# A change to a kernel

A Trainium2 kernel in raw Bass. Each change is traced through the code before it is run; then its result is given, and at the end why.

## The inputs

From the reference program:

~~~python
kernel_name = 'mk_xattn_ffn_d1_seqx_r8_32c9e2'
~~~

The reference program's inputs, by name, type and shape:

~~~text
x: float32 [8, 256, 128]
ctx_1024: float32 [8, 64, 128]
L0_xattn_Wq: float32 [128, 128]
L0_xattn_bq: float32 [128]
L0_xattn_Wk: float32 [128, 128]
L0_xattn_bk: float32 [128]
L0_xattn_Wv: float32 [128, 128]
L0_xattn_bv: float32 [128]
L0_xattn_Wo: float32 [128, 128]
L0_xattn_bo: float32 [128]
L0_ffn_norm1_w: float32 [128]
L0_ffn_norm2_w: float32 [128]
L0_ffn_Wq: float32 [128, 128]
L0_ffn_Wdkv: float32 [64, 128]
L0_ffn_Wuk: float32 [128, 64]
L0_ffn_Wuv: float32 [128, 64]
L0_ffn_Wo: float32 [128, 128]
L0_ffn_ln_g: float32 [64]
L0_ffn_ln_b: float32 [64]
L0_ffn_gate_w: float32 [4, 128]
L0_ffn_gate_b: float32 [4]
L0_ffn_W1: float32 [4, 512, 128]
L0_ffn_b1: float32 [4, 512]
L0_ffn_W2: float32 [4, 128, 512]
L0_ffn_b2: float32 [4, 128]
~~~

## The kernel

This version passes the check below. Parts that the changes do not touch are left out, as marked.

~~~python
from contextlib import ExitStack
import concourse.bass as bass
import numpy as np
from concourse import mybir
F32 = mybir.dt.float32
F16 = mybir.dt.float16
BF16 = mybir.dt.bfloat16
I32 = mybir.dt.int32
ALU = mybir.AluOpType
ACT = mybir.ActivationFunctionType
AX_X = mybir.AxisListType.X
P = 128
B, T, D = 8, 256, 128
S = 64
TT = T // P
NT = B * TT
PAIRS = B // 2
LN_EPS, RMS_EPS = 1e-5, 1e-6
TOPK = 11
WARM = 8
GAIN = 64.0
LOWEST = -3.0e38
WKT, WVT, WQB, WO, BKV, CTX, BO = 0, 128, 256, 385, 513, 515, 1027
PACK1 = BO + D
H, DH, L = 16, 8, 64
SCALE = float(DH) ** -0.5
SROWS = 4 * DH + 1
RING = 4
CHUNK = 2 * (T + P)
UNITS = H // 2
MAXU = 3 * H // 4
WQ, WQR, WDKV, WOF, N1, N2, ROPE = 0, 128, 256, 320, 448, 449, 450
WUK, WUKR, WUV, LNG, LNB = 962, 1090, 1218, 1346, 1347
PACK2 = 1348
E, HID = 4, 512
HK = HID // P
REGION = TT * B + 1
SLOTS = NT + E - 1
RING3 = 4
ROW = 2 * D + 1
NOWHERE = 2 * NT * P
W1, TOKEN, B1, W2 = 0, 2048, 2065, 2081
PACK3 = W2
GATE, N2ROW, GB, RANK, EDGE, SLOT, SLOTP, B2 = 0, 512, 640, 644, 648, 712, 731, 750
PACK4 = B2 + E * D
def build(nc, x, pack1, dft_x, dft_k, inv, pack2, pack3, pack4, sorted_rows, out):
    with ExitStack() as ctx:
        def sb(name, shape, dt=F32):
            return ctx.enter_context(nc.sbuf_tensor(name, shape, dt))
        def sem(name):
            return ctx.enter_context(nc.semaphore(name))
        PS = ctx.enter_context(nc.psum_tensor("PS", [P, 8, 512], F32))
        X = sb("X", [P, NT, D])
        XB = sb("XB", [P, NT, D])
        XN = sb("XN", [P, NT, D])
        w1 = sb("w1", [P, PACK1])
        fx = sb("fx", [P, TT, T])
        fk = sb("fk", [P, T])
        iv = sb("iv", [P, TT, T])
        bst = sb("bst", [P, NT, 6])
        mv = sb("mv", [P, NT, 2])
        rstd = sb("rstd", [P, NT, 2])
        half = sb("half", [P, 2 * NT])
        bkv = sb("bkv", [P, 2, P])
        mn = sb("mn", [P, 257])
        biasbc = sb("biasbc", [P, 257])
        kqv = sb("kqv", [P, PAIRS, 257])
        kb = sb("kb", [P, PAIRS, 2])
        flat = sb("flat", [P, T])
        kd = sb("kd", [P, 4, 512])
        prod = sb("prod", [P, 4, 512])
        cross = sb("cross", [P, 2, PAIRS, 2])
        mean = sb("mean", [B, T])
        top = sb("top", [B, 24])
        work = sb("work", [B, 2, T])
# ... lines 76 to 78 left out
        def tiles(a, par, g):
            return a[:].rearrange("p (g a c h) d -> p g c a (h d)", a=2, c=2, h=TT)[:, g, par]
# ... lines 81 to 107 left out
        probs = sb("probs", [P, RING, CHUNK])
        avs = sb("avs", [P, 2 * T])
        rec = sb("rec", [P // 2, 2 * T])
        attnT = sb("attnT", [P, T])
        EX = [PS[:, 2 * n:2 * n + 2, :].rearrange("p a b -> p (a b)") for n in range(2)]
        AV = PS[:, 6, :]
        def blocks(a, first):
            return bass.AP(a.tensor, a.offset + first, [list(a.ap[0]), [P * H // 2, 2 * TT], [P + DH, H // 2], [1, DH]])
        MISC = PS[:, 7, :]
        def tile_of(a, b, t=0, n=1):
            return a[:].rearrange("p n d -> p (n d)")[:, bass.ds(b * T + t * P, n * P)]
# ... lines 119 to 128 left out
        sqe = sb("sqe", [P, TT])
        rr = sb("rr", [P, TT])
        dot = sb("dot", [P, TT, E, D], BF16)
        logit = sb("logit", [P, TT, E])
        lead = sb("lead", [P, TT, 1])
        tied = sb("tied", [P, TT, E])
        hit = sb("hit", [P, TT, E], BF16)
        cum = sb("cum", [P, E], BF16)
        place = sb("place", [P, TT, E])
# ... lines 138 to 156 left out
        def view(*shape):
            nonlocal used
            n = int(np.prod(shape))
            used += n
            names = "abc"[:len(shape)]
            dims = {c: m for c, m in zip(names, shape)}
            return late[:, used - n:used].rearrange(f"p ({' '.join(names)}) -> p {' '.join(names)}", **dims)
# ... lines 164 to 166 left out
        w3_in, w3_ok, w4_in, w4_ok, blank_ok = (sem(n) for n in ("w3_in", "w3_ok", "w4_in", "w4_ok", "blank_ok"))
        ssq_ok, sqe_ok, rr_ok, xs_ok, rows_ok, logit_ok, choice, hit_ok, place_pe, place_ok, pos_ok, cum_ok = (
            sem(n) for n in ("ssq_ok", "sqe_ok", "rr_ok", "xs_ok", "rows_ok", "logit_ok", "choice", "hit_ok",
                             "place_pe", "place_ok", "pos_ok", "cum_ok"))
        sent, pad_in = [sem("sent0"), sem("sent1")], sem("pad_in")
        total_pe, table, slots_ok = sem("total_pe"), sem("table"), sem("slots_ok")
# ... lines 173 to 188 left out
        sc_pe, exp_ok, mask_ok, av_pe = sem("sc_pe"), sem("exp_ok"), sem("mask_ok"), sem("av_pe")
        rec_ok, attn_ok, fin_pe, x2_ok, vst_ok = (sem(n) for n in (
            "rec_ok", "attn_ok", "fin_pe", "x2_ok", "vst_ok"))
        av_sb, nbias_ok = sem("av_sb"), sem("nbias_ok")
        x_in = [sem(f"x_in{c}") for c in range(4)]
        w1_in, fx_in, fk_in, iv_in = sem("w1_in"), sem("fx_in"), sem("fk_in"), sem("iv_in")
# ... lines 195 to 204 left out
        def table_of(eng, table, first, n, most):
            return nc.values_load_multi_w_load_instructions(
                table[0:1, bass.ds(first, n)], engines=[eng.engine], min_val=0, max_val=most,
                skip_runtime_bounds_check_because="the table's entries are made from counts of tokens")[1]
        def hidden_tile(c):
            return w3[:, W1:W1 + E * HID].rearrange("p (e c k) -> p e c k", e=E, c=HK)[:, :, c]
        def by_expert(a):
            return a[:].rearrange("p (e k) -> p e k", e=E)
        def group(q, ahead):
            return RING3 + ahead if not isinstance(q, int) or q == 0 else SLOTS % RING3
        def later(s, n):
            return not isinstance(s, int) or s + n < SLOTS
        def has(b):
            return not isinstance(b, int) or 0 <= b < B
        def steps(eng, first, last):
            for i in range(first, 2):
                yield i, i % 2
            with eng.Fori(1, 3) as pair:
                yield 2 * pair, 0
                yield 2 * pair + 1, 1
            for i in range(6, last + 1):
                yield i, i % 2
        def slots(eng):
            for k in range(RING3):
                yield 0, k
            with eng.Fori(1, SLOTS // RING3) as q:
                for k in range(RING3):
                    yield q, k
            for k in range(SLOTS % RING3):
                yield SLOTS // RING3, k
        def early(i):
            return isinstance(i, int) and i < 0
        def wait(eng, s, value):
            if not isinstance(value, int) or value > 0:
                eng.wait_ge(s, value)
        def rows_due(i, u, par):
            if u == 7 and has(i - 1) and has(i + 1):
                yield i - 1, 1 - par
            if isinstance(i, int) and i == B and u < 2:
                yield B - 2 + u, u
        def due(i, u, par, unit, last_but_one, last):
            if u == unit and has(i) and has(i - 2):
                yield i - 2, par
            if isinstance(i, int):
                for b, at in ((B - 2, last_but_one), (B - 1, last)):
                    if (i, u) == at:
                        yield b, b % 2
        def settle(eng, b):
            if not isinstance(b, int):
                eng.sem_inc(settled, 1)
        def stack(sp, b, par):
            wait(sp, sc_pe, UNITS * (b - 1))
            settle(sp, b)
            for n, done, dst in ((0, q_ok, qs), (1, k_ok, ks)):
                sp.wait_ge(done, b + 1)
                settle(sp, b)
                for c in range(4):
                    part = c // 2 if n == 0 else c % 2
                    sp.dma_start(dst[DH * c:DH * c + DH, par, :, :], parts[:, n, part, :]).then_inc(stack_in, 16)
        def m_row(sp, b, par, half):
            sp.wait_ge(m_neg, 2 * b + half + 1)
            settle(sp, b)
            wait(sp, sc_pe, UNITS * (b - 1))
            settle(sp, b)
            sp.dma_start(qs[4 * DH:SROWS, par, 8 * half:8 * half + 8, :], mneg[:, half, :]).then_inc(m_in[half], 16)
        def pad(eng, half):
            eng.wait_ge(slots_ok, 1)
            for at in table_of(eng, pad_at, half * E // 2, E // 2, (REGION * E - 1) * P):
                eng.dma_start(sorted_rows[bass.ds(at, P)], blank[:]).then_inc(pad_in, 16)
        @block.sync
        def _(sp):
# ... lines 276 to 287 left out
            for n in range(E - 1):
                at = (REGION * E + n) * P
                sp.dma_start(sorted_rows[at:at + P], blank[:]).then_inc(pad_in, 16)
            for i, par in steps(sp, -2, 8):
                if has(i + 1):
# ... lines 293 to 302 left out
            for q, k in slots(sp):
                s = RING3 * q + k
                at = sp.value_load(slot_row[0:1, bass.ds(s, 1)], min_val=0, max_val=(REGION * E + E - 2) * P)
                if not isinstance(q, int) or q:
                    sp.wait_ge(yT_pe, s - RING3 + 1)
                    sp.wait_ge(res_ok, s - RING3 + 1)
                    sp.wait_ge(where_ok, s - RING3 + 1)
                sp.dma_start(srt[:, k, :], sorted_rows[bass.ds(at, P)]).then_inc(srt_in[k], 16)
            for n in range(2):
                sp.wait_ge(put[n], 16 * ((SLOTS + 1 - n) // 2))
        def negate(act, b, half):
            act.wait_ge(m_pe, 2 * b + half + 1)
            wait(act, m_in[half], 16 * b)
            act.activation(mneg[:, half, :], MISC[0:H // 2, 0:T], ACT.Copy, scale=-1.0).then_inc(m_neg, 1)
        def high_half(act, b, n, total, high):
            act.wait_ge(total, b + 1)
            wait(act, stack_in, 128 * b)
            act.activation(parts[:, n, 0, :], qk[:], ACT.Copy).then_inc(high, 1)
        def scaled(act, b):
            act.wait_ge(nbias_ok, b + 1)
            wait(act, prep_pe, 6 * b - 5)
            settle(act, b)
            for t in range(TT):
                act.activation(hs[:, t, :], tile_of(X, b, t), ACT.Identity, bias=nbias[:, 1, t:t + 1],
                               scale=ars[:, 1, t:t + 1]).then_inc(hs_ok, 1)
# ... lines 328 to 347 left out
        def _(act):
# ... lines 349 to 371 left out
            for i, par in steps(act, -2, B):
                for u in range(UNITS):
# ... lines 374 to 379 left out
                    for b, n in due(i, u, par, 0, (B, 0), (B, 2)):
                        act.wait_ge(rr_ok, b + 1)
                        wait(act, sent[n], 16 * (b - n))
                        settle(act, b)
                        for t in range(TT):
                            act.activation(rows[:, n, t, 0:D], tile_of(XN, b, t), ACT.Copy,
                                           scale=rr[:, t:t + 1]).then_inc(rows_ok, 1)
                    if u == 1 and has(i):
                        negate(act, i, 1)
                    if u == 1 and has(i - 1):
                        b = i - 1
                        act.wait_ge(av_pe, UNITS * (b + 1))
                        wait(act, attn_ok, 4 * b)
                        act.activation(avs[:], AV, ACT.Copy).then_inc(av_sb, 1)
                    if u == 7 and early(i) and not has(i + 1):
                        scaled(act, i + 3)
# ... lines 396 to 417 left out
            def high_features(s, par):
                act.wait_ge(yT_pe, s + 1)
                wait(act, hid_pe, 2 * s - 2)
                act.activation(yh[:, par, :], PS[:, 0, 0:P], ACT.Copy).then_inc(yh_ok, 1)
            def relus(s, par, at):
                act.wait_ge(hid_pe, 2 * s + 1)
                wait(act, out_pe, s - 1)
                settle(act, s)
                for c in range(HK // 2):
                    act.activation(hT3[:, par, c], PS[:, 1 + 2 * par, P * c:P * c + P], ACT.Relu,
                                   bias=w3[:, B1:B1 + E * HK][:, bass.ds(at, HK)][:, c:c + 1]).then_inc(relu_ok[0], 1)
            act.wait_ge(slots_ok, 4)
            columns = table_of(act, slot_h, 0, 1, HK * (E - 1))
# ... lines 431 to 441 left out
        def mask(pool, n, u):
            p = probs[:, u % RING, :]
            pool.wait_ge(exp_ok, n + 1)
            settle(pool, n)
            for blocks in (p[:, 0:2 * T].rearrange("p (h q) -> p h q", h=2)[:, :, 0:P],
                           p[:, 2 * T:CHUNK].rearrange("p (h q) -> p h q", h=2)):
                pool.affine_select(out=blocks, in_=blocks, compare_op=ALU.is_ge, fill=0.0, base=0,
                                   pattern=[[0, 2], [1, P]], channel_multiplier=-1).then_inc(mask_ok, 1)
        @block.gpsimd
        def _(pool):
# ... lines 452 to 467 left out
            for c in range(4):
                pool.wait_ge(stats_b, 4 * (c + 1))
                pool.tensor_scalar(rstd[:, 4 * c:4 * c + 4, 0:1], mv[:, 4 * c:4 * c + 4, 1:2], 1e-5, None,
                                   ALU.add).then_inc(var_eps, 1)
                pool.wait_ge(var_eps, c + 1)
                pool.tensor_tensor(rstd[:, 4 * c:4 * c + 4, 1:2], rstd[:, 4 * c:4 * c + 4, 0:1],
                                   half[:, 0:4].rearrange("p (a b) -> p a b", b=1), ALU.pow).then_inc(rstd_ok, 1)
            pool.wait_ge(w1_in, 16)
            for c in range(4):
                pool.wait_ge(x_in[c], 16)
                for t in range(4 * c, 4 * c + 4):
                    pool.tensor_tensor(XB[:, t, :], X[:, t, :], w1[:, BO:BO + D], ALU.add).then_inc(xb_ok, 1)
            pool.memset(tri[:], 1.0).then_inc(w4_ok, 1)
            pool.memset(onesb[:], 1.0).then_inc(w4_ok, 1)
# ... lines 482 to 490 left out
            pool.tensor_scalar(w3[:, W1:W1 + E * HID], w3[:, W1:W1 + E * HID], w2[:, N2:N2 + 1], GAIN,
                               ALU.mult, ALU.mult).then_inc(w3_ok, 1)
            pool.tensor_scalar(w3[:, B1:B1 + E * HK], w3[:, B1:B1 + E * HK], GAIN, None, ALU.mult).then_inc(w3_ok, 1)
            pool.wait_ge(w4_in, 16)
            gate = w4[:, GATE:GATE + E * D].rearrange("p (e d) -> p e d", e=E)
            pool.tensor_tensor(gate, gate, w4[:, N2ROW:N2ROW + D].rearrange("p (e d) -> p e d", e=1).broadcast_to(
                [P, E, D]), ALU.mult).then_inc(w4_ok, 1)
            for c in range(HK):
                pool.wait_ge(w1_halves, HK + c)
                pool.tensor_tensor(by_expert(w1l[c]), hidden_tile(c), by_expert(w1h[c]), ALU.subtract).then_inc(
                    w1_halves, 1)
            for i, par in steps(pool, -2, B):
                for u in range(UNITS):
                    if has(i):
                        mask(pool, UNITS * i + u, u)
                    if (u == 0 and has(i + 2) and not (early(i) and has(i + 1))) or (u == 3 and early(i) and not has(i + 1)):
# ... lines 507 to 510 left out
                        settle(pool, b)
                        pool.tensor_scalar(aeps[:, 0, :], amv[:, :, 1], LN_EPS, None, ALU.add).then_inc(a_eps, 1)
                        pool.tensor_scalar(aeps[:, 1, :], amv[:, :, 1], 1.0 + RMS_EPS, LN_EPS * RMS_EPS,
                                           ALU.mult, ALU.add).then_inc(a_eps, 1)
                        pool.wait_ge(a_eps, 2 * b + 2)
                        pool.tensor_tensor(ars[:], aeps[:], half[:, 0:2 * TT].rearrange("p (a b) -> p a b", b=TT),
                                           ALU.pow).then_inc(a_rstd, 1)
                    if u == 4 and has(i + 2):
# ... lines 519 to 521 left out
                        settle(pool, b)
                        pool.tensor_scalar(leps[:], lmv[:, :, 1], LN_EPS, None, ALU.add).then_inc(l_eps, 1)
                        pool.wait_ge(l_eps, b + 1)
                        pool.tensor_tensor(lrs[:], leps[:], half[:, 0:TT], ALU.pow).then_inc(l_rstd, 1)
                    if u == (1 if not has(i) else 6 if not has(i + 1) else 7) and has(i - 1):
                        b, n = i - 1, 1 - par
                        pool.wait_ge(ssq_ok, TT * b + TT)
                        wait(pool, rr_ok, b)
                        settle(pool, b)
                        pool.tensor_scalar(sqe[:], ssq[:], 1.0 / D, RMS_EPS, ALU.mult, ALU.add).then_inc(sqe_ok, 1)
                        pool.wait_ge(sqe_ok, b + 1)
                        wait(pool, sent[n], 16 * (b - n))
                        settle(pool, b)
                        pool.tensor_tensor(rr[:], sqe[:], half[:, 0:TT], ALU.pow).then_inc(rr_ok, 1)
                    for b, n in rows_due(i, u, par):
                        for t in range(TT):
                            pool.tensor_tensor(rows[:, n, t, D:2 * D], tile_of(X, b, t), tile_of(XN, b, t),
                                               ALU.add).then_inc(xs_ok, 1)
                        pool.tensor_copy(rows[:, n, :, 2 * D], w3[:, bass.ds(TT * b + TOKEN, TT)]).then_inc(xs_ok, 1)
                    for b, n in due(i, u, par, 6, (B, 0), (B, 2)):
# ... lines 542 to 549 left out
            def residual(q, k):
                s = RING3 * q + k
                at = pool.value_load(slot_b[0:1, bass.ds(s, 1)], min_val=0, max_val=D * (E - 1))
                pool.wait_ge(srt_in[k], 16 * (q + 1))
                wait(pool, fin_ok, s - RING3 + 1)
                settle(pool, s)
                pool.tensor_tensor(res[:, k, :], srt[:, k, D:2 * D], w4[:, B2:B2 + E * D][:, bass.ds(at, D)],
                                   ALU.add).then_inc(res_ok, 1)
            residual(0, 0)
            residual(0, 1)
# ... lines 560 to 582 left out
        def weigh(pe, b, par, u):
            n = UNITS * b + u
            pe.wait_ge(mask_ok, 2 * n + 2)
            if u == 0:
                wait(pe, av_sb, b)
                pe.wait_ge(v_sb, b + 1)
            for j in range(2):
                h = 2 * u + j
                out = AV[:, T * (h // 8):T * (h // 8) + T]
                pe.matmul(out, vst[:, par, 0, h, :], probs[:, u % RING, T * j:T * j + T], start=(h % 8 == 0),
                          stop=False, skip_group_check=True)
                ins = pe.matmul(out[:, P:T], vst[:, par, 1, h, :], probs[:, u % RING, 2 * T + P * j:2 * T + P * j + P],
                                start=False, stop=(h % 8 == 7), skip_group_check=True)
            ins.then_inc(av_pe, 1)
# ... lines 597 to 619 left out
        def turn_maxima(pe, b, par, half):
            pe.wait_ge(max_ok, MAXU * b + (half + 1) * MAXU // 2)
            if half == 0 and has(b + 1):
                pe.wait_ge(latT_sb, b + 2)
            elif half == 0:
                pe.wait_ge(place_ok, b - 2)
            elif has(b + 1):
                pe.wait_ge(k_tmp, b + 2)
            else:
                pe.wait_ge(m_neg, 2 * b + 1)
            for t in range(TT):
                ins = pe.transpose(MISC[0:H // 2, P * t:P * t + P], mx[:, par, t, 8 * half:8 * half + 8], ident[:])
            ins.then_inc(m_pe, 1)
        def finish(pe, b):
            pe.wait_ge(attn_ok, 4 * b + 4)
            if has(b + 3):
                pe.wait_ge(q_tmp, b + 4)
            elif has(b + 2):
                pe.wait_ge(v_sb, b + 3)
            elif has(b + 1):
                pe.wait_ge(m_neg, 2 * b + 4)
            else:
                pe.wait_ge(place_ok, b)
            for t in range(TT):
                ins = pe.matmul(MISC[:, P * t:P * t + P], attnT[:, P * t:P * t + P], w2[:, WOF:WOF + P],
                                start=True, stop=True)
            ins.then_inc(fin_pe, 1)
        def places(pe, b):
            pe.wait_ge(hit_ok, b + 1)
            wait(pe, cum_ok, TT * b)
            if has(b + 2):
                pe.wait_ge(x2_ok, b + 2)
            elif has(b + 1):
                pe.wait_ge(place_ok, b)
            else:
                pe.wait_ge(x2_ok, b + 1)
            settle(pe, b)
            for t in range(TT):
                o = MISC[:, E * t:E * t + E]
                pe.matmul(o, tri[:], hit[:, t, :], start=True, stop=False)
                for before in range(t):
                    pe.matmul(o, onesb[:], hit[:, before, :], start=False, stop=False)
                ins = pe.matmul(o, onesb[:], cum[:], start=False, stop=True)
            ins.then_inc(place_pe, 1)
        def values(pe, b):
            pe.wait_ge(k_tmp, b + 1)
            wait(pe, m_neg, 2 * b)
            for t in range(TT):
                ins = pe.matmul(MISC[:, P * t:P * t + P], latT[:, P * t:P * t + P], w2[0:L, WUV:WUV + P],
                                start=True, stop=True)
            ins.then_inc(prep_pe, 1)
        def prep_pe_step(pe, b, n):
            if n == 0:
                pe.wait_ge(hs_ok, TT * (b + 1))
                wait(pe, v_sb, b)
                for t in range(TT):
                    ins = pe.transpose(MISC[:, P * t:P * t + P], hs[:, t, :], ident[:])
                ins.then_inc(prep_pe, 1)
            if n == 1:
                pe.wait_ge(hT_sb, b + 1)
                for t in range(TT):
                    ins = pe.matmul(MISC[:, L * t:L * t + L], hT[:, P * t:P * t + P], w2[:, WDKV:WDKV + L],
                                    start=True, stop=True)
                ins.then_inc(prep_pe, 1)
            if n == 2:
                pe.wait_ge(lat_sb, b + 1)
                pe.matmul(MISC[:, 0:T], w2[:, WQ:WQ + P], hT[:], start=True, stop=True)
                pe.matmul(MISC[:, T:2 * T], w2[:, WQR:WQR + P], hT[:], start=True, stop=True).then_inc(prep_pe, 1)
            if n == 3:
                pe.wait_ge(latn_ok, TT * (b + 1))
                if has(b - 4):
                    pe.wait_ge(place_ok, b - 3)
                elif has(b - 3):
                    pe.wait_ge(x2_ok, b - 2)
                else:
                    pe.wait_ge(q_tmp, b + 1)
                settle(pe, b)
                for t in range(TT):
                    ins = pe.transpose(MISC[0:L, P * t:P * t + P], latn[:, t, :], ident[:])
                ins.then_inc(prep_pe, 1)
            if n == 4:
                pe.wait_ge(latT_sb, b + 1)
                wait(pe, m_neg, 2 * b - 1)
                pe.matmul(MISC[:, 0:T], w2[0:L, WUK:WUK + P], latT[:], start=True, stop=True)
                pe.matmul(MISC[:, T:2 * T], w2[0:L, WUKR:WUKR + P], latT[:], start=True,
                          stop=True).then_inc(prep_pe, 1)
        @block.tensor
        def _(pe):
# ... lines 708 to 743 left out
            for n in range(WARM):
                pe.matmul(PS[:, 5, :], w1[:, 0:P], fx[:].rearrange("p a b -> p (a b)"), start=True, stop=True)
            for b in range(B):
                pe.wait_ge(circ_in[b], 16)
                rows = slice(S * (b % 2), S * (b % 2) + S)
                for h in range(TT):
                    at = T * (b // 2 % 2) + P * h
                    ins = pe.matmul(PS[:, 2 * (b % 2) + b // 4, at:at + P], circ[rows, b // 2, P * h:P * h + P],
                                    kqv[rows, b // 2, 129:257], start=True, stop=True)
                ins.then_inc(x1_pe, 1)
            pe.wait_ge(ids, 4)
            pe.wait_ge(vst_ok, 3)
            pe.wait_ge(w2_ok, 2)
            pe.wait_ge(ones_in, 16)
            pe.wait_ge(x1_ok, 4)
            pe.wait_ge(w4_ok, 3 + E)
            for i, par in steps(pe, -2, B):
                for u in range(UNITS):
                    if has(i):
                        scores(pe, i, par, u)
                    if u == 1 and has(i):
                        turn_maxima(pe, i, par, 1)
                    if u == 2 and has(i + 1):
                        values(pe, i + 1)
                    if u == 3 and has(i + 2) and has(i):
                        prep_pe_step(pe, i + 2, 0)
                    if u == 5 and has(i - 1) and has(i):
                        finish(pe, i - 1)
                    if u == 6 and has(i + 2):
                        prep_pe_step(pe, i + 2, 3)
                    if u >= 2 and has(i):
                        weigh(pe, i, par, u - 2)
                    if u < 2 and has(i - 1):
                        weigh(pe, i - 1, 1 - par, UNITS - 2 + u)
                    if u == 4 and has(i + 2):
                        prep_pe_step(pe, i + 2, 2)
                    if u == 1 and has(i - 1) and not has(i):
                        finish(pe, i - 1)
                    for b, _ in due(i, u, par, 5, (B, 0), (B, 3)):
                        places(pe, b)
                    if u == 6 and has(i + 1):
                        turn_maxima(pe, i + 1, 1 - par, 0)
                    if u in (2, 3, 6) and has(i + 2) and not has(i):
                        prep_pe_step(pe, i + 2, u - 2)
                    if u >= 2 and has(i + 1):
                        maxima(pe, i + 1, 1 - par, 2 * (u - 2))
                        maxima(pe, i + 1, 1 - par, 2 * (u - 2) + 1)
                    if u in (3, 6) and has(i + 2) and has(i):
                        prep_pe_step(pe, i + 2, u - 2)
            pe.wait_ge(cum_ok, TT * B)
            pe.matmul(MISC[:, 0:E], onesb[:], cum[:], start=True, stop=True).then_inc(total_pe, 1)
            def turn_rows(q, k):
                s = RING3 * q + k
                pe.wait_ge(srt_in[k], 16 * (q + 1))
                wait(pe, yl_ok, s)
                pe.transpose(PS[:, 0, 0:P], srt[:, k, 0:D], ident[:]).then_inc(yT_pe, 1)
            def hidden(s, par, c, at):
                o = PS[:, 1 + 2 * par + c // 2, P * (c % 2):P * (c % 2) + P]
                high, low = w1h[c][:, bass.ds(at, P)], w1l[c][:, bass.ds(at, P)]
                pe.matmul(o, high, yh[:, par, :], start=True, stop=False)
                pe.matmul(o, high, yl[:, par, :], start=False, stop=False)
                ins = pe.matmul(o, low, yh[:, par, :], start=False, stop=True)
                if c % 2:
                    ins.then_inc(hid_pe, 1)
            pe.wait_ge(slots_ok, 4)
            pe.wait_ge(w1_halves, 2 * HK)
            pe.wait_ge(second_in, 16 * HK)
            weights = table_of(pe, slot_b, 0, 2, D * (E - 1))
            for s in range(3):
                turn_rows(0, s)
            for s in range(2):
                pe.wait_ge(yl_ok, s + 1)
                for c in range(HK):
                    hidden(s, s, c, weights[s])
            for q, k in slots(pe):
                s, par = RING3 * q + k, k % 2
# ... lines 820 to 835 left out
        def norm(dve, c):
            dve.wait_ge(rstd_ok, c + 1)
            for t in range(4 * c, 4 * c + 4):
                dve.tensor_scalar(XN[:, t, :], X[:, t, :], mv[:, t, 0:1], rstd[:, t, 1:2],
                                  ALU.subtract, ALU.mult).then_inc(xn_ok, 1)
        def rotate(dve, b, filled, tmp, total):
            dve.wait_ge(prep_pe, filled)
            dve.tensor_tensor(rope[:], MISC, w2[:, ROPE:ROPE + 512], ALU.mult).then_inc(tmp, 1)
            dve.wait_ge(tmp, b + 1)
            dve.tensor_tensor(qk[:], rope[:, 0:T], rope[:, T:2 * T], ALU.add).then_inc(total, 1)
            dve.wait_ge(total, b + 1)
        def low_half(dve, b, n, high, done):
            wait(dve, stack_in, 128 * b)
            dve.wait_ge(high, b + 1)
            dve.tensor_tensor(parts[:, n, 1, :], qk[:], parts[:, n, 0, :], ALU.subtract).then_inc(done, 1)
        def prep_dve(dve, b, u):
            if u == 0:
                for t in range(TT):
                    dve.bn_stats(ast[:, t, :], tile_of(X, b, t)).then_inc(a_stats, 1)
                for t in range(TT):
                    dve.wait_ge(a_stats, TT * b + t + 1)
                    settle(dve, b)
                    dve.bn_aggr(amv[:, t, :], ast[:, t, :]).then_inc(a_aggr, 1)
            if u == 1:
                dve.wait_ge(a_rstd, b + 1)
                wait(dve, hs_ok, TT * b)
                wait(dve, xn1_ok, TT * b)
                dve.scalar_tensor_tensor(out=nbias[:], in0=amv[:, :, 0:1].rearrange("p t a -> p a t").broadcast_to(
                    [P, 2, TT]), scalar=-1.0, in1=ars[:], op0=ALU.mult, op1=ALU.mult).then_inc(nbias_ok, 1)
            if u == 4:
                dve.wait_ge(lat_sb, b + 1)
                for t in range(TT):
                    dve.bn_stats(lst[:, t, :], lat[:, t, :]).then_inc(l_stats, 1)
                for t in range(TT):
                    dve.wait_ge(l_stats, TT * b + t + 1)
                    settle(dve, b)
                    dve.bn_aggr(lmv[:, t, :], lst[:, t, :]).then_inc(l_aggr, 1)
            if u == 4:
                rotate(dve, b, 6 * b + 3, q_tmp, q_sum)
            if u == 5:
                dve.wait_ge(l_rstd, b + 1)
                for t in range(TT):
                    dve.tensor_scalar(latn[:, t, :], lat[:, t, :], lmv[:, t, 0:1], lrs[:, t:t + 1],
                                      ALU.subtract, ALU.mult).then_inc(latn_ok, 1)
            if u == 7:
                rotate(dve, b, 6 * b + 5, k_tmp, k_sum)
        def normalize(dve, b, parts_of):
            for c in parts_of:
                dve.wait_ge(av_sb, b + 1)
                dve.reciprocal(rec[:, P * c:P * c + P], avs[P // 2:P, P * c:P * c + P]).then_inc(rec_ok, 1)
            for c in parts_of:
                dve.wait_ge(rec_ok, 4 * b + c + 1)
                wait(dve, fin_pe, b)
                n, at = c // 2, P * (c % 2)
                dve.tensor_tensor(attnT[64 * n:64 * n + 64, at:at + P], avs[0:P // 2, P * c:P * c + P],
                                  rec[:, P * c:P * c + P], ALU.mult).then_inc(attn_ok, 1)
        def row_max(dve, b, par, v):
            dve.wait_ge(max_pe, MAXU * b + v + 1)
            bank = PS[:, 4 + v % 2, :]
            g, r = v // 3, v % 3
            if r < 2:
                dve.tensor_reduce(mx[:, par, 1, 4 * g + 2 * r:4 * g + 2 * r + 2],
                                  bank.rearrange("p (h k) -> p h k", h=2), AX_X, ALU.max).then_inc(max_ok, 1)
            else:
                dve.tensor_reduce(mx[:, par, 0, 4 * g:4 * g + 4],
                                  bank.rearrange("p (h k) -> p h k", h=4), AX_X, ALU.max).then_inc(max_ok, 1)
        def score(dve, b):
            dve.wait_ge(x2_ok, b + 1)
            for t in range(TT):
                for e in range(E):
                    dve.scalar_tensor_tensor(out=dot[:, t, e], in0=tile_of(XN, b, t), scalar=1.0,
                                             in1=w4[:, GATE + D * e:GATE + D * e + D], op0=ALU.mult, op1=ALU.mult,
                                             accum_out=logit[:, t, e:e + 1]).then_inc(logit_ok, 1)
        def choose(dve, b):
            row = lambda at: w4[:, at:at + E].rearrange("p (t e) -> p t e", t=1).broadcast_to([P, TT, E])
            dve.wait_ge(logit_ok, TT * E * (b + 1))
            dve.wait_ge(rr_ok, b + 1)
            dve.tensor_tensor(logit[:], logit[:], rr[:].rearrange("p (t e) -> p t e", e=1).broadcast_to([P, TT, E]),
                              ALU.mult).then_inc(choice, 1)
            dve.wait_ge(choice, 6 * b + 1)
            dve.tensor_tensor(logit[:], logit[:], row(GB), ALU.add).then_inc(choice, 1)
            dve.wait_ge(choice, 6 * b + 2)
            dve.tensor_reduce(lead[:], logit[:], AX_X, ALU.max).then_inc(choice, 1)
            dve.wait_ge(choice, 6 * b + 3)
            dve.tensor_tensor(tied[:], logit[:], lead[:].broadcast_to([P, TT, E]), ALU.is_equal).then_inc(choice, 1)
            dve.wait_ge(choice, 6 * b + 4)
            dve.tensor_tensor(tied[:], tied[:], row(RANK), ALU.mult).then_inc(choice, 1)
            dve.wait_ge(choice, 6 * b + 5)
            dve.tensor_reduce(lead[:], tied[:], AX_X, ALU.max).then_inc(choice, 1)
            dve.wait_ge(choice, 6 * b + 6)
            wait(dve, cum_ok, TT * b)
            dve.tensor_tensor(hit[:], row(RANK), lead[:].broadcast_to([P, TT, E]), ALU.is_equal).then_inc(hit_ok, 1)
        def rank(dve, b, par):
            dve.wait_ge(place_pe, b + 1)
            dve.tensor_tensor(place[:], MISC[:, 0:TT * E].rearrange("p (t e) -> p t e", t=TT), hit[:],
                              ALU.mult).then_inc(place_ok, 1)
            dve.wait_ge(hit_ok, b + 1)
            for t in range(TT):
                wait(dve, cum_ok, TT * b + t)
                dve.tensor_tensor(cum[:], cum[:], hit[:, t, :], ALU.add).then_inc(cum_ok, 1)
            dve.wait_ge(place_ok, b + 1)
            with nc.allow_low_precision(reason="row numbers are whole"):
                dve.tensor_reduce(pos[:, par, :].rearrange("p (t e) -> p t e", e=1), place[:], AX_X,
                                  ALU.add).then_inc(pos_ok, 1)
        @block.vector
        def _(dve):
            for c in range(4):
                dve.wait_ge(x_in[c], 16)
                for t in range(4 * c, 4 * c + 4):
                    dve.bn_stats(bst[:, t, :], X[:, t, :]).then_inc(stats_a, 1)
                for t in range(4 * c, 4 * c + 4):
                    dve.wait_ge(stats_a, t + 1)
                    dve.bn_aggr(mv[:, t, :], bst[:, t, :]).then_inc(stats_b, 1)
                if c == 0:
                    dve.wait_ge(w1_in, 16)
                    for n in range(2):
                        dve.tensor_copy(bkv[:, n, :], w1[:, BKV + n:BKV + n + 1].broadcast_to([P, P])).then_inc(
                            bias_rows, 1)
                    dve.wait_ge(fold_pe, 1)
                    dve.tensor_copy(mn[:], PS[:, 4, 0:257]).then_inc(fold_sb, 1)
                if c == 1:
                    dve.wait_ge(fold_pe, 2)
                    dve.tensor_copy(biasbc[:], PS[:, 5, 0:257]).then_inc(fold_sb, 1)
                    norm(dve, 0)
                    dve.wait_ge(fold_sb, 2)
                    for n in range(PAIRS):
                        dve.wait_ge(kqv_pe, n + 1)
                        dve.tensor_tensor(kqv[:, n, :], PS[:, n, 0:257], biasbc[:], ALU.add).then_inc(kqv_sb, 1)
                if c > 1:
                    norm(dve, c - 1)
# ... lines 966 to 971 left out
            for n in range(4):
                dve.wait_ge(xdft_pe, n + 1)
                dve.wait_ge(kdft_sb, n + 1)
                dve.tensor_tensor(prod[:, n, :], PS[:, n, :], kd[:, n, :], ALU.mult).then_inc(prod_ok, 1)
                dve.wait_ge(prod_ok, n + 1)
                dve.tensor_reduce(cross[:, n % 2, :, n // 2:n // 2 + 1], prod[:, n, :].rearrange("p (a b) -> p a b", b=P),
                                  AX_X, ALU.add).then_inc(cross_ok, 1)
            dve.wait_ge(w2_in, 16)
            dve.tensor_scalar(w2[:, WQ:WDKV + L], w2[:, WQ:WDKV + L], w2[:, N1:N1 + 1], None,
                              ALU.mult).then_inc(w2_ok, 1)
            dve.wait_ge(ids, 3)
            dve.tensor_copy(identb[:], ident[:]).then_inc(w2_ok, 1)
# ... lines 984 to 986 left out
            dve.wait_ge(topk, 2)
            dve.max(top[:, 0:8], mean[:]).then_inc(topk, 1)
            dve.wait_ge(topk, 3)
            dve.tensor_scalar(tot[:, 0:1], top[:, 0:1], -1.0, None, ALU.mult).then_inc(topk, 1)
            dve.match_replace(work[:, 0, :], top[:, 0:8], mean[:], LOWEST).then_inc(topk, 1)
            dve.wait_ge(topk, 5)
            dve.max(top[:, 8:16], work[:, 0, :]).then_inc(topk, 1)
            dve.wait_ge(topk, 6)
            dve.tensor_copy(top[:, 16:16 + TOPK - 8], top[:, 8:8 + TOPK - 8]).then_inc(topk, 1)
            dve.wait_ge(topk, 7)
            dve.match_replace(work[:, 0, :], top[:, 16:24], work[:, 0, :], LOWEST).then_inc(topk, 1)
            dve.wait_ge(topk, 8)
            dve.wait_ge(mean_exp, 1)
            dve.scalar_tensor_tensor(out=work[:, 0, :], in0=work[:, 0, :], scalar=0.99 * LOWEST, in1=work[:, 1, :],
                                     op0=ALU.is_le, op1=ALU.mult, accum_out=tot[:, 1:2]).then_inc(topk, 1)
            dve.wait_ge(topk, 9)
            dve.reciprocal(tot[:, 2:3], tot[:, 1:2]).then_inc(topk, 1)
            dve.wait_ge(topk, 10)
            dve.tensor_scalar(soft[:].rearrange("p (a b) -> p a b", a=2), work[:, 0:1, :].broadcast_to([B, 2, T]),
                              tot[:, 2:3], None, ALU.mult).then_inc(soft_ok, 1)
            dve.wait_ge(xb_ok, NT)
            for n in range(4):
                par, g = n % 2, n // 2
                dve.wait_ge(x1_pe, 4 * g + 3 + par)
                dve.tensor_tensor(tiles(X, par, g), PS[:, 2 * par + g, :].rearrange("p (a d) -> p a d", d=T),
                                  tiles(XB, par, g), ALU.add).then_inc(x1_ok, 1)
                if n == 0:
                    dve.wait_ge(x1_ok, 1)
                    prep_dve(dve, 0, 0)
                if n == 1:
                    prep_dve(dve, 0, 1)
            dve.wait_ge(w4_ok, 3 + E + 1)
            dve.wait_ge(x1_ok, 4)
            for i, par in steps(dve, -2, B):
                for u in range(UNITS):
                    if u == (5 if has(i) else 1) and has(i - 1):
                        b = i - 1
                        dve.wait_ge(fin_pe, b + 1)
                        dve.wait_ge(xn1_ok, TT * (b + 1))
                        dve.tensor_tensor(tile_of(XN, b, 0, TT), MISC[:, 0:T], tile_of(XN, b, 0, TT),
                                          ALU.add).then_inc(x2_ok, 1)
                    if has(i + 2) and u == 0 and not early(i):
                        prep_dve(dve, i + 2, 0)
                    for b, _ in due(i, u, par, 0, (B - 1, 7), (B, 1)):
                        score(dve, b)
                    for b, _ in due(i, u, par, 0, (B, 0), (B, 2)):
                        choose(dve, b)
                    for b, n in due(i, u, par, 5, (B, 0), (B, 3)):
                        rank(dve, b, n)
                    if has(i - 1) and not has(i) and u == 0:
                        normalize(dve, i - 1, range(4))
                    if has(i + 2) and u == 1 and not early(i):
                        prep_dve(dve, i + 2, 1)
                    if u == 3 and has(i + 3) and not has(i + 1):
                        prep_dve(dve, i + 3, 0)
                    if has(i - 1) and has(i) and 1 <= u <= 4:
                        normalize(dve, i - 1, [u - 1])
                    if has(i + 2) and u >= 2:
                        prep_dve(dve, i + 2, u)
                    if u == 6 and has(i + 3) and not has(i + 1):
                        prep_dve(dve, i + 3, 1)
                    if u == 7 and has(i + 2) and not has(i):
                        low_half(dve, i + 2, 1, k_hi, k_ok)
                    if u >= 2 and has(i + 1):
                        row_max(dve, i + 1, 1 - par, 2 * (u - 2))
                        row_max(dve, i + 1, 1 - par, 2 * (u - 2) + 1)
                    if u == 4 and has(i + 2):
                        low_half(dve, i + 2, 0, q_hi, q_ok)
                    if u == 7 and has(i + 2) and has(i):
                        low_half(dve, i + 2, 1, k_hi, k_ok)
            dve.wait_ge(total_pe, 1)
            flat_of = lambda a: a.rearrange("p (e n) -> p e n", n=1)
            edges = w4[0:1, EDGE:EDGE + E * NT].rearrange("p (e n) -> p e n", e=E)
            dve.tensor_tensor(full[:], flat_of(MISC[0:1, 0:E]).broadcast_to([1, E, NT]), edges,
                              ALU.is_gt).then_inc(table, 1)
            dve.tensor_copy(pad_at[:], MISC[0:1, 0:E]).then_inc(slots_ok, 1)
            dve.wait_ge(table, 1)
            dve.tensor_reduce(flat_of(count[:]), full[:], AX_X, ALU.add).then_inc(table, 1)
            dve.wait_ge(table, 2)
            dve.tensor_scalar(shift[:], count[:], -1.0, float(REGION), ALU.mult, ALU.add).then_inc(table, 1)
            dve.tensor_copy(ends[:, 0:1], count[:, 0:1]).then_inc(table, 1)
            for e in range(1, E):
                dve.wait_ge(table, 3 + e)
                dve.tensor_tensor(ends[:, e:e + 1], ends[:, e - 1:e], count[:, e:e + 1], ALU.add).then_inc(table, 1)
            dve.wait_ge(table, 3 + E)
            slot = w4[0:1, SLOT:SLOT + SLOTS]
            across = lambda a: a.rearrange("p (n e) -> p n e", n=1).broadcast_to([1, SLOTS, E])
            dve.tensor_tensor(beyond[:], slot.rearrange("p (n e) -> p n e", e=1).broadcast_to([1, SLOTS, E]),
                              across(ends[:]), ALU.is_ge).then_inc(table, 1)
            dve.wait_ge(table, 4 + E)
            dve.tensor_tensor(skip[:], beyond[:], across(shift[:]), ALU.mult).then_inc(table, 1)
            dve.tensor_reduce(chosen[:].rearrange("p (n e) -> p n e", e=1), beyond[:, :, 0:E - 1], AX_X,
                              ALU.add).then_inc(table, 1)
            dve.wait_ge(table, 5 + E)
            dve.tensor_reduce(base[:].rearrange("p (n e) -> p n e", e=1), skip[:], AX_X, ALU.add).then_inc(table, 1)
            dve.wait_ge(table, 6 + E)
            dve.tensor_scalar(slot_b[:], chosen[:], float(D), None, ALU.mult).then_inc(slots_ok, 1)
            dve.tensor_scalar(slot_h[:], chosen[:], float(HK), None, ALU.mult).then_inc(slots_ok, 1)
            dve.wait_ge(table, 7 + E)
            dve.scalar_tensor_tensor(out=slot_row[:], in0=base[:], scalar=float(P), in1=w4[0:1, SLOTP:SLOTP + SLOTS],
                                     op0=ALU.mult, op1=ALU.add).then_inc(slots_ok, 1)
            def low_features(s, par):
                dve.wait_ge(yh_ok, s + 1)
                wait(dve, hid_pe, 2 * s - 2)
                dve.tensor_tensor(yl[:, par, :], PS[:, 0, 0:P], yh[:, par, :], ALU.subtract).then_inc(yl_ok, 1)
            def relus(s, par, at):
                dve.wait_ge(hid_pe, 2 * s + 2)
                wait(dve, out_pe, s - 1)
                for c in range(HK // 2, HK):
                    dve.tensor_scalar(hT3[:, par, c], PS[:, 2 + 2 * par, P * (c % 2):P * (c % 2) + P],
                                      w3[:, B1:B1 + E * HK][:, bass.ds(at, HK)][:, c:c + 1], 0.0, ALU.add,
                                      ALU.max).then_inc(relu_ok[1], 1)
            dve.wait_ge(slots_ok, 4)
            columns = table_of(dve, slot_h, 0, 1, HK * (E - 1))
            def numbers(q, k):
                dve.wait_ge(srt_in[k], 16 * (q + 1))
                wait(dve, put[k % 2], 32 * q - 16 + 16 * (k // 2) if not isinstance(q, int) or q else 0)
                dve.tensor_copy(where[:, k:k + 1], srt[:, k, 2 * D:ROW]).then_inc(where_ok, 1)
            for s in range(3):
# ... lines 1106 to 1109 left out
            for q, k in slots(dve):
# ... lines 1111 to 1121 left out
                dve.scalar_tensor_tensor(out=fin[:, k, :], in0=PS[:, 5 + par, 0:D], scalar=1.0 / GAIN,
                                         in1=res[:, k, :], op0=ALU.mult, op1=ALU.add).then_inc(fin_ok, 1)
def fourier():
    t, f = np.arange(T), np.arange(T // 2)
# ... lines 1126 to 1136 left out
def rotation():
    half = DH // 2
    freq = (1.0 / 10000.0 ** (np.arange(half, dtype=np.float32) / np.float32(half))).astype(np.float32)
    ang = (np.arange(T, dtype=np.float32)[:, None] * freq[None]).astype(np.float32)
    cos, sin = np.cos(ang), np.sin(ang)
    return (np.repeat(np.concatenate([cos, cos], 1).T, H, 0), np.repeat(np.concatenate([-sin, sin], 1).T, H, 0))
def kernel(**inputs):
# ... lines 1144 to 1149 left out
    pack1 = np.concatenate([xa("Wk").T, xa("Wv").T, xa("Wq").T, xa("bq")[:, None], xa("Wo"), xa("bk")[:, None],
                            xa("bv")[:, None], ctx_t, np.broadcast_to(xa("bo"), (P, D))], 1)
    rows = np.arange(D).reshape(H, DH)
    by_feature, partner = rows.T.reshape(D), np.roll(rows, DH // 2, axis=1).T.reshape(D)
# ... lines 1154 to 1172 left out
    aps = {k: nc.dram_tensor(k, v.shape, mybir.dt.from_np(v.dtype), kind="ExternalInput").ap()
           for k, v in arrays.items()}
    out = nc.dram_tensor("out", (B, T, D), F32, kind="ExternalOutput").ap()
    sorted_rows = nc.dram_tensor("sorted_rows", ((REGION * E + E - 1) * P, ROW), F32, kind="Internal").ap()
# ... lines 1177 to 1180 left out
~~~

## The check

Each version is built for the chip and then run in the instruction-level simulator with its race detector on. The run must end, and the outputs must be finite and agree with the reference within bounds. A version can fail by a data race, a semaphore race, a deadlock, NaN or inf, wrong values, a read of memory that it has not written, or a refusal by the build. The simulator fills memory that was never written with NaN and refuses most reads of bytes that still belong to an earlier tile.

## Change 1, to the kernel above

~~~diff
--- before.py
+++ after.py
@@ -36,6 +36,7 @@
 HK = HID // P
 REGION = TT * B + 1
 SLOTS = NT + E - 1
+CHOICES = 7
 RING3 = 4
 ROW = 2 * D + 1
 NOWHERE = 2 * NT * P
@@ -777,10 +778,10 @@
                         weigh(pe, i - 1, 1 - par, UNITS - 2 + u)
                     if u == 4 and has(i + 2):
                         prep_pe_step(pe, i + 2, 2)
+                    for b, _ in due(i, u, par, 5, (B, 1), (B, 3)):
+                        places(pe, b)
                     if u == 1 and has(i - 1) and not has(i):
                         finish(pe, i - 1)
-                    for b, _ in due(i, u, par, 5, (B, 0), (B, 3)):
-                        places(pe, b)
                     if u == 6 and has(i + 1):
                         turn_maxima(pe, i + 1, 1 - par, 0)
                     if u in (2, 3, 6) and has(i + 2) and not has(i):
@@ -879,16 +880,15 @@
                                       ALU.subtract, ALU.mult).then_inc(latn_ok, 1)
             if u == 7:
                 rotate(dve, b, 6 * b + 5, k_tmp, k_sum)
-        def normalize(dve, b, parts_of):
-            for c in parts_of:
-                dve.wait_ge(av_sb, b + 1)
-                dve.reciprocal(rec[:, P * c:P * c + P], avs[P // 2:P, P * c:P * c + P]).then_inc(rec_ok, 1)
-            for c in parts_of:
-                dve.wait_ge(rec_ok, 4 * b + c + 1)
-                wait(dve, fin_pe, b)
-                n, at = c // 2, P * (c % 2)
-                dve.tensor_tensor(attnT[64 * n:64 * n + 64, at:at + P], avs[0:P // 2, P * c:P * c + P],
-                                  rec[:, P * c:P * c + P], ALU.mult).then_inc(attn_ok, 1)
+        def sums_inverse(dve, b, c):
+            dve.wait_ge(av_sb, b + 1)
+            dve.reciprocal(rec[:, P * c:P * c + P], avs[P // 2:P, P * c:P * c + P]).then_inc(rec_ok, 1)
+        def normalize(dve, b, c):
+            dve.wait_ge(rec_ok, 4 * b + c + 1)
+            wait(dve, fin_pe, b)
+            n, at = c // 2, P * (c % 2)
+            dve.tensor_tensor(attnT[64 * n:64 * n + 64, at:at + P], avs[0:P // 2, P * c:P * c + P],
+                              rec[:, P * c:P * c + P], ALU.mult).then_inc(attn_ok, 1)
         def row_max(dve, b, par, v):
             dve.wait_ge(max_pe, MAXU * b + v + 1)
             bank = PS[:, 4 + v % 2, :]
@@ -906,25 +906,30 @@
                     dve.scalar_tensor_tensor(out=dot[:, t, e], in0=tile_of(XN, b, t), scalar=1.0,
                                              in1=w4[:, GATE + D * e:GATE + D * e + D], op0=ALU.mult, op1=ALU.mult,
                                              accum_out=logit[:, t, e:e + 1]).then_inc(logit_ok, 1)
-        def choose(dve, b):
+        def choose(dve, b, step):
             row = lambda at: w4[:, at:at + E].rearrange("p (t e) -> p t e", t=1).broadcast_to([P, TT, E])
-            dve.wait_ge(logit_ok, TT * E * (b + 1))
-            dve.wait_ge(rr_ok, b + 1)
-            dve.tensor_tensor(logit[:], logit[:], rr[:].rearrange("p (t e) -> p t e", e=1).broadcast_to([P, TT, E]),
-                              ALU.mult).then_inc(choice, 1)
-            dve.wait_ge(choice, 6 * b + 1)
-            dve.tensor_tensor(logit[:], logit[:], row(GB), ALU.add).then_inc(choice, 1)
-            dve.wait_ge(choice, 6 * b + 2)
-            dve.tensor_reduce(lead[:], logit[:], AX_X, ALU.max).then_inc(choice, 1)
-            dve.wait_ge(choice, 6 * b + 3)
-            dve.tensor_tensor(tied[:], logit[:], lead[:].broadcast_to([P, TT, E]), ALU.is_equal).then_inc(choice, 1)
-            dve.wait_ge(choice, 6 * b + 4)
-            dve.tensor_tensor(tied[:], tied[:], row(RANK), ALU.mult).then_inc(choice, 1)
-            dve.wait_ge(choice, 6 * b + 5)
-            dve.tensor_reduce(lead[:], tied[:], AX_X, ALU.max).then_inc(choice, 1)
-            dve.wait_ge(choice, 6 * b + 6)
-            wait(dve, cum_ok, TT * b)
-            dve.tensor_tensor(hit[:], row(RANK), lead[:].broadcast_to([P, TT, E]), ALU.is_equal).then_inc(hit_ok, 1)
+            if step > 0:
+                dve.wait_ge(choice, (CHOICES - 1) * b + step)
+            if step == 0:
+                dve.wait_ge(logit_ok, TT * E * (b + 1))
+                dve.wait_ge(rr_ok, b + 1)
+                dve.tensor_tensor(logit[:], logit[:], rr[:].rearrange("p (t e) -> p t e", e=1).broadcast_to(
+                    [P, TT, E]), ALU.mult).then_inc(choice, 1)
+            if step == 1:
+                dve.tensor_tensor(logit[:], logit[:], row(GB), ALU.add).then_inc(choice, 1)
+            if step == 2:
+                dve.tensor_reduce(lead[:], logit[:], AX_X, ALU.max).then_inc(choice, 1)
+            if step == 3:
+                dve.tensor_tensor(tied[:], logit[:], lead[:].broadcast_to([P, TT, E]), ALU.is_equal).then_inc(
+                    choice, 1)
+            if step == 4:
+                dve.tensor_tensor(tied[:], tied[:], row(RANK), ALU.mult).then_inc(choice, 1)
+            if step == 5:
+                dve.tensor_reduce(lead[:], tied[:], AX_X, ALU.max).then_inc(choice, 1)
+            if step == 6:
+                wait(dve, cum_ok, TT * b)
+                dve.tensor_tensor(hit[:], row(RANK), lead[:].broadcast_to([P, TT, E]), ALU.is_equal).then_inc(
+                    hit_ok, 1)
         def rank(dve, b, par):
             dve.wait_ge(place_pe, b + 1)
             dve.tensor_tensor(place[:], MISC[:, 0:TT * E].rearrange("p (t e) -> p t e", t=TT), hit[:],
@@ -1029,18 +1034,27 @@
                         prep_dve(dve, i + 2, 0)
                     for b, _ in due(i, u, par, 0, (B - 1, 7), (B, 1)):
                         score(dve, b)
-                    for b, _ in due(i, u, par, 0, (B, 0), (B, 2)):
-                        choose(dve, b)
+                    if has(i - 1) and not has(i) and u in (0, 2):
+                        for step in range(CHOICES):
+                            choose(dve, B - 2 + u // 2, step)
                     for b, n in due(i, u, par, 5, (B, 0), (B, 3)):
                         rank(dve, b, n)
                     if has(i - 1) and not has(i) and u == 0:
-                        normalize(dve, i - 1, range(4))
+                        for c in range(4):
+                            sums_inverse(dve, i - 1, c)
+                        for c in range(4):
+                            normalize(dve, i - 1, c)
                     if has(i + 2) and u == 1 and not early(i):
                         prep_dve(dve, i + 2, 1)
                     if u == 3 and has(i + 3) and not has(i + 1):
                         prep_dve(dve, i + 3, 0)
                     if has(i - 1) and has(i) and 1 <= u <= 4:
-                        normalize(dve, i - 1, [u - 1])
+                        if has(i - 2):
+                            choose(dve, i - 2, 2 * u - 2)
+                        sums_inverse(dve, i - 1, u - 1)
+                        if has(i - 2) and 2 * u - 1 < CHOICES:
+                            choose(dve, i - 2, 2 * u - 1)
+                        normalize(dve, i - 1, u - 1)
                     if has(i + 2) and u >= 2:
                         prep_dve(dve, i + 2, u)
                     if u == 6 and has(i + 3) and not has(i + 1):
~~~

### Trace

1. The hunks in order.
   - A constant `CHOICES = 7`.
   - PE: the `places` loop moves ahead of `finish` for the no-`has(i)` case, and its first late point goes from (B, 0) to (B, 1). It touches MISC (bank 7), `hit`, `cum`, `place_pe`.
   - DVE: `normalize` is split into `sums_inverse(b, c)` and `normalize(b, c)` (`avs`, `rec`, `attnT`, `rec_ok`, `attn_ok`).
   - DVE: `choose` takes a `step` from 0 to 6 (`logit`, `rr`, `lead`, `tied`, `hit`, `choice`, `hit_ok`).
   - DVE loop: at i = 8, all of `choose` runs at u 0 and 2. For i = 2..7 its steps are placed among the reciprocals and products at u 1..4.

2. Is every step issued exactly once per batch? In the inner block, u=1 gives steps 0 and 1, u=2 gives 2 and 3, u=3 gives 4 and 5, u=4 gives 6, and step 7 is stopped by `2 * u - 1 < CHOICES`. The guard `has(i - 2)` inside `has(i - 1) and has(i)` holds for i = 2..7, so b = 0..5. At i = 1, `has(-1)` is false and nothing is issued. For a symbolic i (2..5), `has` is True, so the steps are emitted in the loop body. At i = 8, `B - 2 + u // 2` gives 6 at u=0 and 7 at u=2. Batches 0..7 are each covered once.

3. Do the `choice` counts still agree? Steps 0..5 add six per batch. `(CHOICES - 1) * b + step` is 6b+step. Batch 0 waits 1..6, batch 3 waits 19..24, batch 7 waits 43..48. These are the removed numbers, including the wait for 6b+6 before `hit`. Step 0 keeps its `logit_ok` and `rr_ok` waits, and step 6 keeps `cum_ok`. Only DVE raises `choice`, so no foreign increment can meet a wait.

4. Same-engine reads after writes matter here: the Trainium skill's VectorE page says the pipeline drain does not make a dependent read safe without a semaphore. Step 1 reads `logit` from step 0 under 6b+1, step 2 under 6b+2, step 3 reads `lead` under 6b+3, step 4 `tied` under 6b+4, step 5 under 6b+5, step 6 `lead` under 6b+6. The reciprocals and products placed between touch only `avs`, `rec`, `attnT`. The product for c waits `rec_ok` at 4b+c+1. At i = 8, four reciprocals precede four products, counts 29..32, as removed. All RAW pairs have a wait.

5. Can the next batch overwrite a buffer still being read? `score(i-2)` at u=0 writes `logit`. The last reader from the former batch, step 3, was observed by step 4's wait in the former iteration. `score(6)` is at (7, 7), after choose(5) at (7, 1..4). `score(7)` is at (8, 1), after choose(6) at (8, 0). `lead` is read by step 6, whose completion `rank` observes through `dve.wait_ge(hit_ok, b + 1)` before the next step 2. `hit` is rewritten after `wait(dve, cum_ok, TT * b)`, which follows `rank(b-1)`. That rank waited `place_pe`, hence PE's reads too. These close.

6. Can Pool overwrite `rr` before the delayed step 0 reads it? Pool writes rr(i-1) in iteration i, at u=7 (u=6 for i=7, u=1 for i=8), after `pool.wait_ge(ssq_ok, TT * b + TT)` with b = i-1. Those sums are of the rows that `x2_ok` announces, and DVE writes x2(i-1) at u=5 of iteration i. Step 0 ran at u=1 and step 1's wait on `choice` saw it complete before u=5. For i = 3: choose(1) reads rr(1) at u=1, rr(2) needs x2(2) at u=5. At i = 8, choose(6) is at u=0 and x2(7) at u=1. The ACT lines that raise `ssq_ok` are left out; they are unchanged, and their sums need the x2 rows. The order holds through that chain.

7. Does moving `hit_ok` later stall anyone? PE reaches `places(i-2)` at u=5, after `finish(i-1)`, which needs `attn_ok` of 4i, raised at DVE u=4. Step 6 is issued before the last of those products. Step 0 needs rr(i-2), written by Pool at (i-1, 7); step 6 needs `cum_ok` 2(i-2), from rank at (i-1, 5). Nothing waited for comes from a later point of DVE's own stream. For i = 2, `cum_ok` 0 emits no wait for an integer; a symbolic value waits for 0 and passes. No cycle.

8. The end of the pipeline. PE at (8, 0) issues weigh(7, 6). At (8, 1): weigh(7, 7), then places(6), then finish(7). DVE at (8, 0): choose(6), then rank(6) waiting `place_pe` 7, then the normalization of batch 7. Is there a ring? places(6) waits `hit_ok` 7 (choose(6)), `cum_ok` 12 and `place_ok` 6 (rank(5)). weigh(7, 7) waits `mask_ok` 2·63+2 = 128, raised by Pool at (7, 7). That mask precedes in Pool's stream anything needing rank(6). Its exp lies in left-out ACT lines; the score it consumes is issued by PE at (7, 7), before this point.

9. finish(7) waits `attn_ok` 32 and, as `has(8)` is false, `place_ok` 7 from rank(6). With places(6) issued before it on PE, rank(6) can run, then DVE normalizes: its `av_sb` 8 comes from ACT at (8, 1) after `av_pe` 64, raised by weigh(7, 7). Then finish(7), x2(7) at DVE (8, 1), score(7), choose(7) at u=2 and places(7) at PE (8, 3). Batch 7's `rr_ok` 8 comes from Pool at (8, 1) after ssq(7). The wait order is acyclic. Had places(6) stood behind finish(7), the two would wait on each other; the diff places it ahead.

10. MISC, bank 7, at the end: the Trainium skill's PSUM page says two engines in one bank and quadrant collide even at different addresses. places(5) waits `x2_ok` 7, so x2(6) has read bank 7. places(6) waits `place_ok` 6, so rank(5) has read it. finish(7) waits `place_ok` 7, rank(6)'s read. places(7) waits `x2_ok` 8, x2(7)'s read. Between weigh and places only AV (bank 6) is written by PE. No concurrent access appears.

11. Do the interleaved DVE operands raise a hang? The two-input products take `avs[0:P // 2]` and `rec`, both starting at partition 0. The choose operands also start at partition 0, so no instruction has its two SBUF inputs in different quadrants. Shapes, dtypes and engines are those of the removed instructions, no buffer is added, and each instruction follows at most two waits, as before. Other printed callers of the old signatures do not remain.

12. Weighing: no step ended in a fault. The riskiest access is the delayed read of `rr` in step 0. It is closed by step 1's wait on `choice` ahead of x2 and by Pool's `pool.wait_ge(ssq_ok, TT * b + TT)`. The riskiest ordering, places(6) against finish(7), is closed by the new position on PE. The forecast is a pass, with the left-out ACT lines as the small remainder.

Verdict before the run: it passes the check (chance of passing: 94 in 100).

### Result

The version passed the check.

## Why change 1 passed

A near version deadlocked:

~~~text
DeadlockException: Deadlock detected!
simulate(): machine quiescent with 7 timeline(s) still parked — deadlock:
  Core 0: DVE waits for an instruction of its own.
  The program has branches, so an instruction said to be still to come may never run.
  Core 0: DVE is stuck at I-4414 (EventSemaphore, just before kernel.py:916): logit_ok (Sem113) is 0 and must be >= 56. DVE I-4738 (TensorScalarPtr, kernel.py:906) would add 1, but comes 175 instructions after this wait, on the same engine; 47 more instructions would add to it.
[cut]
~~~

From that version to this one:

~~~diff
--- before.py
+++ after.py
@@ -1035,5 +1035,5 @@
                     for b, _ in due(i, u, par, 0, (B - 1, 7), (B, 1)):
                         score(dve, b)
-                    if not has(i) and u in (0, 2):
+                    if has(i - 1) and not has(i) and u in (0, 2):
                         for step in range(CHOICES):
                             choose(dve, B - 2 + u // 2, step)
~~~

The change folds the last two `choose` calls into `if has(i - 1) and not has(i) and u in (0, 2)`. This is where it could most easily have broken. `steps(dve, -2, B)` starts at i = -2 and -1, where `not has(i)` is true just as at i = 8. Only `has(i - 1)` tells them apart: `has(-3)` and `has(-2)` are false, `has(7)` is true. The block therefore runs only at i = 8.

The near version dropped that test. At i = -2, u = 0 it issued `choose(dve, 6, 0)`, whose first wait is `dve.wait_ge(logit_ok, TT * E * (b + 1))`, or 2·4·7 = 56. That is the message's "must be >= 56" with `logit_ok` at 0. The message puts the adders, I-4738 among them, later on the same engine; they are the products of `score`. DVE runs its stream in order, so the wait could never be met. The rule is in the code and the message: a wait for a count above 0 must not precede, on its own engine, the only instructions that raise its semaphore.

The other ordering at the tail also holds. `finish(7)` waits `place_ok` 7, which needs `rank(6)` and hence `places(6)`. The diff puts `places` ahead of that `finish`.

On a chip. No chip run of this version is shown, and a pass in the simulator leaves that open.

The trace in hindsight. The forecast was right. Step 9 decided the tail order: `places(6)` ahead of `finish(7)` on PE. The counts hold: `choice` waits 43..48 for batch 7, `rec_ok` 29..32, `attn_ok` 32, `mask_ok` 128. Steps 1 and 2 took the new guard as meaning i = 8 without trying i = -2 and -1, and step 12 did not list it among the riskiest places, though the near version broke there. Steps 6, 8 and 9 leaned on left-out ACT lines for the `ssq_ok` and exp positions (the `av_sb` lines are printed); the pass bears these out for this simulator run only.

To carry over. When a per-batch call is replaced by a guard on the loop index in a software pipeline with a prologue, evaluate the guard at the negative trips as well as the last one, and check that its waits do not precede the increments of their own engine that they need.
